# First hand-scheduled raw Bass kernel for a ViT tower: patch embedding with layernorm, ALiBi causal attention, and a fake-quantised gated FFN

A Trainium2 kernel in raw Bass, reviewed for correctness before it was run.

## The reference

~~~python
import numpy as np
import jax
import jax.numpy as jnp
def _softmax(x, axis=-1):
    return jax.nn.softmax(x, axis=axis)
def _gelu(x):
    return jax.nn.gelu(x, approximate=True)
def _silu(x):
    return jax.nn.silu(x)
def _sigmoid(x):
    return jax.nn.sigmoid(x)
def _layernorm(x, axis=-1, eps=1e-05):
    m = jnp.mean(x, axis=axis, keepdims=True)
    v = jnp.var(x, axis=axis, keepdims=True)
    return (x - m) / jnp.sqrt(v + eps)
def _scatter_add(tgt, idx, src, axis=0):
    return tgt.at[idx].add(src)
def _segment_sum(src, seg, n):
    return jax.ops.segment_sum(src, seg, n)
kernel_name = 'mk_vit_tower_postln_d1_tok_img1024_r4_051fca'
def setup_inputs(seed: int=0):
    np.random.seed(seed)
    _w = jnp.asarray
    def _rec_inputs():
        import jax
        import jax.numpy as jnp
        _rk = jax.random.key(seed)
        x = -0.00016672 + 0.999947 * jax.random.normal(jax.random.fold_in(_rk, 1), (16, 3, 96, 96), jnp.float32)
        return x
    x = _rec_inputs()
    def _L0_tok_setup():
        import jax, jax.numpy as jnp
        import numpy as np
        PATCH = 16
        EPS = 1e-05
        def _patchify(x, p):
            B, C, H, W = x.shape
            hp, wp = (H // p, W // p)
            x = x.reshape(B, C, hp, p, wp, p)
            x = x.transpose(0, 2, 4, 1, 3, 5)
            return x.reshape(B, hp * wp, C * p * p)
        key = jax.random.key(seed)
        ks = jax.random.split(key, 6)
        B, C, H = (64, 3, 96)
        E = 256
        P = PATCH
        N = (H // P) ** 2
        D = C * P * P
        x = jax.random.normal(ks[0], (B, C, H, H), dtype=jnp.float32)
        W = jax.random.normal(ks[1], (D, E), dtype=jnp.float32) * (1.0 / np.sqrt(D))
        b = jnp.zeros((E,), dtype=jnp.float32)
        cls_token = jax.random.normal(ks[2], (1, 1, E), dtype=jnp.float32) * 0.02
        pos_embedding = jax.random.normal(ks[3], (1, N + 1, E), dtype=jnp.float32) * 0.02
        gamma = jnp.ones((E,), dtype=jnp.float32)
        beta = jnp.zeros((E,), dtype=jnp.float32)
        return {'x': x, 'W': W, 'b': b, 'cls_token': cls_token, 'pos_embedding': pos_embedding, 'gamma': gamma, 'beta': beta}
    _L0_tok_all = _L0_tok_setup()
    _L0_tok_in = {k: v for k, v in _L0_tok_all.items() if k in ('W', 'b', 'cls_token', 'pos_embedding', 'gamma', 'beta')}
    del _L0_tok_all
    def _L0_attn_setup():
        import math
        import jax, jax.numpy as jnp
        import numpy as np
        def get_alibi_slopes(n_heads: int) -> jnp.ndarray:
            def _pow2_slopes(n):
                i = jnp.arange(1, n + 1, dtype=jnp.float32)
                return jnp.power(2.0, -8.0 * i / n)
            if n_heads & n_heads - 1 == 0:
                return _pow2_slopes(n_heads)
            nearest = 2 ** math.ceil(math.log2(n_heads))
            full = _pow2_slopes(nearest)
            half = nearest // 2
            half_slopes = _pow2_slopes(half)
            extra = full[jnp.arange(half) * 2 + 1]
            return jnp.concatenate([half_slopes, extra])[:n_heads]
        def build_alibi_bias(n_heads: int, T: int, causal: bool=True) -> jnp.ndarray:
            slopes = get_alibi_slopes(n_heads)
            idx = jnp.arange(T)
            rel = jnp.abs(idx[:, None] - idx[None, :]).astype(jnp.float32)
            bias = -slopes[:, None, None] * rel[None]
            if causal:
                future = idx[None, :] > idx[:, None]
                bias = jnp.where(future[None], -jnp.inf, bias)
            return bias
        key = jax.random.key(seed)
        ks = jax.random.split(key, 5)
        B, T, C = (2, 512, 256)
        s = 0.02
        return {'x': jax.random.normal(ks[0], (B, T, C), dtype=jnp.float32), 'Wq': jax.random.normal(ks[1], (C, C), dtype=jnp.float32) * s, 'Wk': jax.random.normal(ks[2], (C, C), dtype=jnp.float32) * s, 'Wv': jax.random.normal(ks[3], (C, C), dtype=jnp.float32) * s, 'Wo': jax.random.normal(ks[4], (C, C), dtype=jnp.float32) * s}
    _L0_attn_all = _L0_attn_setup()
    _L0_attn_in = {k: v for k, v in _L0_attn_all.items() if k in ('Wq', 'Wk', 'Wv', 'Wo')}
    del _L0_attn_all
    def _L0_ffn_setup():
        import jax, jax.numpy as jnp
        import numpy as np
        QMAX = 127.0
        def _ste_round(v):
            return v + jax.lax.stop_gradient(jnp.round(v) - v)
        def _act_fake_quant(x, clip_factor):
            scale = jax.nn.sigmoid(clip_factor) * jnp.max(jnp.abs(x)) / QMAX
            return jnp.clip(_ste_round(x / scale), -QMAX - 1.0, QMAX) * scale
        def _weight_fake_quant(w):
            scale = jnp.max(jnp.abs(w), axis=1, keepdims=True) / QMAX
            return jnp.clip(_ste_round(w / scale), -QMAX - 1.0, QMAX) * scale
        key = jax.random.key(seed)
        k1, k2, k3, k4 = jax.random.split(key, 4)
        B, S, H, I = (8, 2048, 256, 704)
        return {'x': jax.random.normal(k1, (B, S, H), dtype=jnp.float32), 'clip_x': jnp.full((1,), 4.0, dtype=jnp.float32), 'clip_down': jnp.full((1,), 4.0, dtype=jnp.float32), 'w_gate': jax.random.normal(k2, (I, H), dtype=jnp.float32) * 0.02, 'w_up': jax.random.normal(k3, (I, H), dtype=jnp.float32) * 0.02, 'w_down': jax.random.normal(k4, (H, I), dtype=jnp.float32) * 0.02}
    _L0_ffn_all = _L0_ffn_setup()
    _L0_ffn_in = {k: v for k, v in _L0_ffn_all.items() if k in ('clip_x', 'clip_down', 'w_gate', 'w_up', 'w_down')}
    del _L0_ffn_all
    return {'x': x, 'L0_tok_W': _L0_tok_in['W'], 'L0_tok_b': _L0_tok_in['b'], 'L0_tok_cls_token': _L0_tok_in['cls_token'], 'L0_tok_pos_embedding': _L0_tok_in['pos_embedding'], 'L0_tok_gamma': _L0_tok_in['gamma'], 'L0_tok_beta': _L0_tok_in['beta'], 'L0_attn_Wq': _L0_attn_in['Wq'], 'L0_attn_Wk': _L0_attn_in['Wk'], 'L0_attn_Wv': _L0_attn_in['Wv'], 'L0_attn_Wo': _L0_attn_in['Wo'], 'L0_ffn_clip_x': _L0_ffn_in['clip_x'], 'L0_ffn_clip_down': _L0_ffn_in['clip_down'], 'L0_ffn_w_gate': _L0_ffn_in['w_gate'], 'L0_ffn_w_up': _L0_ffn_in['w_up'], 'L0_ffn_w_down': _L0_ffn_in['w_down']}
def reference(x, L0_tok_W, L0_tok_b, L0_tok_cls_token, L0_tok_pos_embedding, L0_tok_gamma, L0_tok_beta, L0_attn_Wq, L0_attn_Wk, L0_attn_Wv, L0_attn_Wo, L0_ffn_clip_x, L0_ffn_clip_down, L0_ffn_w_gate, L0_ffn_w_up, L0_ffn_w_down):
    import jax
    import jax.numpy as jnp
    def _L0_tok_ref(x, W, b, cls_token, pos_embedding, gamma, beta):
        import jax, jax.numpy as jnp
        import numpy as np
        PATCH = 16
        EPS = 1e-05
        def _patchify(x, p):
            B, C, H, W = x.shape
            hp, wp = (H // p, W // p)
            x = x.reshape(B, C, hp, p, wp, p)
            x = x.transpose(0, 2, 4, 1, 3, 5)
            return x.reshape(B, hp * wp, C * p * p)
        B = x.shape[0]
        patches = _patchify(x, PATCH)
        tok = jnp.einsum('bnd,de->bne', patches, W) + b
        cls = jnp.broadcast_to(cls_token, (B, 1, tok.shape[-1]))
        h = jnp.concatenate([cls, tok], axis=1) + pos_embedding
        mu = jnp.mean(h, axis=-1, keepdims=True)
        var = jnp.mean(jnp.square(h - mu), axis=-1, keepdims=True)
        out = (h - mu) * jax.lax.rsqrt(var + EPS) * gamma + beta
        return out
    def _L0_attn_ref(x, Wq, Wk, Wv, Wo):
        import math
        import jax, jax.numpy as jnp
        import numpy as np
        def get_alibi_slopes(n_heads: int) -> jnp.ndarray:
            def _pow2_slopes(n):
                i = jnp.arange(1, n + 1, dtype=jnp.float32)
                return jnp.power(2.0, -8.0 * i / n)
            if n_heads & n_heads - 1 == 0:
                return _pow2_slopes(n_heads)
            nearest = 2 ** math.ceil(math.log2(n_heads))
            full = _pow2_slopes(nearest)
            half = nearest // 2
            half_slopes = _pow2_slopes(half)
            extra = full[jnp.arange(half) * 2 + 1]
            return jnp.concatenate([half_slopes, extra])[:n_heads]
        def build_alibi_bias(n_heads: int, T: int, causal: bool=True) -> jnp.ndarray:
            slopes = get_alibi_slopes(n_heads)
            idx = jnp.arange(T)
            rel = jnp.abs(idx[:, None] - idx[None, :]).astype(jnp.float32)
            bias = -slopes[:, None, None] * rel[None]
            if causal:
                future = idx[None, :] > idx[:, None]
                bias = jnp.where(future[None], -jnp.inf, bias)
            return bias
        B, T, C = x.shape
        H = 16
        D = C // H
        scale = D ** (-0.5)
        def proj_split(W):
            t = jnp.einsum('btc,dc->btd', x, W)
            return t.reshape(B, T, H, D).transpose(0, 2, 1, 3)
        q, k, v = (proj_split(Wq), proj_split(Wk), proj_split(Wv))
        scores = jnp.einsum('bhtd,bhsd->bhts', q, k) * scale
        bias = build_alibi_bias(H, T, causal=True)
        scores = scores + bias[None]
        attn = jax.nn.softmax(scores, axis=-1)
        out = jnp.einsum('bhts,bhsd->bhtd', attn, v)
        out = out.transpose(0, 2, 1, 3).reshape(B, T, C)
        return jnp.einsum('btc,dc->btd', out, Wo)
    def _L0_ffn_ref(x, clip_x, clip_down, w_gate, w_up, w_down):
        import jax, jax.numpy as jnp
        import numpy as np
        QMAX = 127.0
        def _ste_round(v):
            return v + jax.lax.stop_gradient(jnp.round(v) - v)
        def _act_fake_quant(x, clip_factor):
            scale = jax.nn.sigmoid(clip_factor) * jnp.max(jnp.abs(x)) / QMAX
            return jnp.clip(_ste_round(x / scale), -QMAX - 1.0, QMAX) * scale
        def _weight_fake_quant(w):
            scale = jnp.max(jnp.abs(w), axis=1, keepdims=True) / QMAX
            return jnp.clip(_ste_round(w / scale), -QMAX - 1.0, QMAX) * scale
        xq = _act_fake_quant(x, clip_x[0])
        gate = jnp.einsum('bsh,ih->bsi', xq, _weight_fake_quant(w_gate))
        up = jnp.einsum('bsh,ih->bsi', xq, _weight_fake_quant(w_up))
        h = _act_fake_quant(jax.nn.silu(gate) * up, clip_down[0])
        return jnp.einsum('bsi,hi->bsh', h, _weight_fake_quant(w_down))
    h = _L0_tok_ref(x, L0_tok_W, L0_tok_b, L0_tok_cls_token, L0_tok_pos_embedding, L0_tok_gamma, L0_tok_beta)
    h = _layernorm(h + _L0_attn_ref(h, L0_attn_Wq, L0_attn_Wk, L0_attn_Wv, L0_attn_Wo), axis=-1)
    h = _layernorm(h + _L0_ffn_ref(h, L0_ffn_clip_x, L0_ffn_clip_down, L0_ffn_w_gate, L0_ffn_w_up, L0_ffn_w_down), axis=-1)
    return h
_drawn_inputs = setup_inputs
def setup_inputs(seed=0):
    import zlib
    import numpy as np
    out = dict(_drawn_inputs(seed))
    spreads = {'L0_tok_b': (0.0, 0.1), 'L0_tok_gamma': (1.0, 0.2), 'L0_tok_beta': (0.0, 0.1)}
    factors = {'L0_attn_Wq': 8.0, 'L0_attn_Wk': 8.0}
    for name, (base, spread) in spreads.items():
        noise = np.random.default_rng([zlib.crc32(name.encode()), seed]).standard_normal(out[name].shape)
        drawn = base * np.exp(spread * noise) if base else spread * noise
        out[name] = jnp.asarray(drawn.astype(out[name].dtype))
    for name, factor in factors.items():
        out[name] = (out[name] * factor).astype(out[name].dtype)
    return out
~~~

## The kernel

A first version; none has passed the check yet.

The kernel runs the whole network (592 tokens, width 256, 16 heads, FFN width 704) on one core, with every engine's program and all semaphores written by hand. Two images share the 128 partitions during attention. Heads are separated by parity-masked keys on 32-row PE tiles, and a block-masked value matrix with an appended ones column supplies the softmax denominator. The fake quantisation runs as true integers: values are rounded through int8, multiplied as bf16, and rescaled per feature and per column. GpSimd quantises weights while attention runs, and all eight PSUM banks are reused from phase to phase.

~~~python
from contextlib import ExitStack
import concourse.bass as bass
from concourse import mybir
F32 = mybir.dt.float32
BF16 = mybir.dt.bfloat16
I8 = mybir.dt.int8
ALU = mybir.AluOpType
ACT = mybir.ActivationFunctionType
AX = mybir.AxisListType.X
P = 128
B, HP, PATCH, CH = 16, 6, 16, 3
NT = HP * HP + 1
E = 256
KD = CH * PATCH * PATCH // P
TOK = B * NT
TILES = -(-TOK // P)
ROWS = [min(P, TOK - P * t) for t in range(TILES)]
TOKP = TILES * P
EC = E // P
HALF = TOK // 2
H, D = 16, 16
HPC = P // D
RG = 4
PAIRS = B // 2
G = 3
GROUPS = -(-H // G)
GH = [min(G, H - G * g) for g in range(GROUPS)]
DV = D + 1
BANK = 512
OB_GROUPS = 3
OB_HEADS = [G * OB_GROUPS, H - G * OB_GROUPS]
F = 704
FT = -(-F // P)
FTAIL = F - P * (FT - 1)
EPS = 1e-5
QMAX = 127.0
MASKED = -1e30
WB = 8
def build(nc, x_tiles, x_tail, w_tok, pos_rows, pos_select, gamma_cols, beta_cols, gamma_rows,
          beta_rows, w_q, w_k, w_v, w_o, clips, w_gate, w_up, w_down, identity, alibi,
          head_parity, stack_mask, out):
    with ExitStack() as ctx:
        def sb(name, shape, dt=F32):
            return ctx.enter_context(nc.sbuf_tensor(name, shape, dt))
        def ps(name, shape):
            return ctx.enter_context(nc.psum_tensor(name, shape, F32))
        def sem(name):
            return ctx.enter_context(nc.semaphore(name))
        xT = sb("xT", [P, TILES, KD, P])
        wtok = sb("wtok", [P, KD, E])
        posr = sb("posr", [NT + 2, E])
        sel = sb("sel", [NT + 2, TOKP])
        gcol = sb("gcol", [P, EC])
        bcol = sb("bcol", [P, EC])
        grow = sb("grow", [P, E])
        brow = sb("brow", [P, E])
        wq = sb("wq", [P, EC, E])
        wk = sb("wk", [P, EC, E])
        wv = sb("wv", [P, EC, E])
        wo = sb("wo", [P, EC, E])
        clip = sb("clip", [1, 2])
        wg = sb("wg", [P, FT, E])
        wu = sb("wu", [P, FT, E])
        wd = sb("wd", [P, EC, F])
        ident = sb("ident", [P, P])
        identb = sb("identb", [P, P], BF16)
        bias = sb("bias", [P, RG, EC * 2 * NT])
        parity = sb("parity", [P, 2])
        smask = sb("smask", [G * NT, H])
        ones = sb("ones", [1, P])
        n1 = sb("n1", [P, TILES, E])
        hres = sb("hres", [P, TILES, E])
        hT = sb("hT", [P, EC, TOKP])
        qT = sb("qT", [P, EC, TOKP])
        k2 = sb("k2", [P, EC, 2, TOK])
        vT = sb("vT", [P, EC, B, G, NT])
        vbd = sb("vbd", [G * NT, B, H, DV])
        score = sb("score", [P, 2, H, NT])
        shifted = sb("shifted", [P, 2, H, NT])
        prob = sb("prob", [P, 2, H * NT])
        nmax = sb("nmax", [P, 2, H])
        pT = sb("pT", [P, 2, GROUPS, 2, 64])
        rsum = sb("rsum", [P, H])
        attn = sb("attn", [P, 2, E])
        aT = sb("aT", [P, EC, TOKP])
        res1 = sb("res1", [P, TILES, E])
        x2 = sb("x2", [P, TILES, E])
        x2q8 = sb("x2q8", [P, EC, TOKP], I8)
        x2q = sb("x2q", [P, EC, TOKP], BF16)
        sil = sb("sil", [P, 2, 2, HALF])
        hraw = xT[:, :, :, :].rearrange("p t k n -> p (t k n)")[:, 0:FT * TOK].rearrange(
            "p (f a n) -> p f a n", f=FT, a=2)
        hq8 = sb("hq8", [P, FT, TOK], I8)
        hq = k2[:, :, :, :].rearrange("p c e n -> p (c e n)").bitcast(BF16)[:, 0:FT * TOK].rearrange(
            "p (f n) -> p f n", f=FT)
        res2 = sb("res2", [P, TILES, E])
        y = sb("y", [P, TILES, E])
        WT = 2 * FT + EC
        wmax = sb("wmax", [P, WT])
        wscale = sb("wscale", [P, WT])
        winv = sb("winv", [P, WT])
        wgu8 = sb("wgu8", [P, 2 * FT, E], I8)
        wguq = sb("wguq", [P, 2 * FT, E], BF16)
        wd8 = sb("wd8", [P, EC, F], I8)
        wdq = sb("wdq", [P, EC, F], BF16)
        wguT = sb("wguT", [P, EC * 2 * FT, P], BF16)
        wdT = sb("wdT", [P, FT, EC, P], BF16)
        dscale = sb("dscale", [P, E])
        stats = sb("stats", [P, 3, TILES, 6])
        mv = sb("mv", [P, 3, TILES, 2])
        std = sb("std", [P, 3, TILES])
        rstd = sb("rstd", [P, 3, TILES])
        sig = sb("sig", [1, 2])
        amax = sb("amax", [P, 2, 8])
        amaxr = sb("amaxr", [P, 2])
        gscale = sb("gscale", [1, 2, 4])
        ascale = sb("ascale", [P, 2, 2])
        gus = sb("gus", [P, 2 * FT])
        hsc = sb("hsc", [P, FT])
        pA = ps("pA", [P, RG, BANK])
        pB = ps("pB", [P, 2, BANK])
        pC = ps("pC", [P, 2, BANK])
        in_wtok, in_pos, in_q, in_kv, in_cols, in_rows = map(
            sem, ("in_wtok", "in_pos", "in_q", "in_kv", "in_cols", "in_rows"))
        in_x = [sem(f"in_x{t}") for t in range(TILES)]
        in_ident, in_attn, in_wo, in_clip, in_gate, in_up, in_down = map(
            sem, ("in_ident", "in_attn", "in_wo", "in_clip", "in_gate", "in_up", "in_down"))
        pool_const, pool_hres, pool_sub, pool_wq = map(
            sem, ("pool_const", "pool_hres", "pool_sub", "pool_wq"))
        pool_step, pool_ones = sem("pool_step"), sem("pool_ones")
        pe_emb, pe_nT, pe_q, pe_k, pe_v, pe_vr, pe_score, pe_pt, pe_pt2, pe_at, pe_pv = map(
            sem, ("pe_emb", "pe_nT", "pe_q", "pe_k", "pe_v", "pe_vr", "pe_score", "pe_pt", "pe_pt2", "pe_at", "pe_pv"))
        pe_wo, pe_x2t, pe_wt, pe_dsc, pe_gmax, pe_gb, pe_gu, pe_down = map(
            sem, ("pe_wo", "pe_x2t", "pe_wt", "pe_dsc", "pe_gmax", "pe_gb", "pe_gu", "pe_down"))
        dve_step, dve_var, dve_n, dve_k, dve_biased, dve_max, dve_vbd, dve_attn = map(
            sem, ("dve_step", "dve_var", "dve_n", "dve_k", "dve_biased", "dve_max", "dve_vbd", "dve_attn"))
        dve_winv, dve_x2, dve_amax, dve_g, dve_gb, dve_x2q, dve_h, dve_hq, dve_ydq, dve_y = map(
            sem, ("dve_winv", "dve_x2", "dve_amax", "dve_g", "dve_gb", "dve_x2q", "dve_h", "dve_hq", "dve_ydq",
                  "dve_y"))
        dve_dsc, dve_gus, dve_hsc, dve_sig = map(sem, ("dve_dsc", "dve_gus", "dve_hsc", "dve_sig"))
        act_std, act_hT, act_q, act_v, act_exp, act_pt, act_at, act_wt, act_idb, act_sig = map(
            sem, ("act_std", "act_hT", "act_q", "act_v", "act_exp", "act_pt", "act_at", "act_wt", "act_idb",
                  "act_sig"))
        act_x2q8, act_sil, act_hq8 = map(sem, ("act_x2q8", "act_sil", "act_hq8"))
        stored = sem("stored")
        UNITS = [(m, c, th) for th in range(2) for m in "KQV" for c in range(EC)]
        unit_bank = [pC[:, 0], pC[:, 1], pA[:, 2], pA[:, 3]]
        def unit_waits(eng, u):
            m, c, th = UNITS[u]
            n = EC * th + c + 1
            eng.wait_ge({"K": dve_k, "Q": act_q, "V": act_v}[m], n)
        vr_bank = [pB[:, 0], pB[:, 1], pC[:, 0], pC[:, 1]]
        def tok(t):
            return slice(P * t, P * t + ROWS[t])
        def stacked(c, img):
            return vT[:, c, img].rearrange("p r n -> p (r n)")
        def x2T_at(t):
            bank = [pC[:, 0], pC[:, 1], pA[:, 3]][t // 2]
            return bank.rearrange("p (c n) -> p c n", c=EC)[:, :, P * (t % 2):P * (t % 2) + ROWS[t]]
        def gu_bank(t, which, half):
            if t % 2 == 0:
                return pA[:, 2 * which + half]
            return (pB if which == 0 else pC)[:, half]
        block = ctx.enter_context(nc.Block())
        @block.sync
        def _(sp):
            sp.dma_start(wtok[:, 0:KD // 2], w_tok[:, 0:KD // 2]).then_inc(in_wtok, 16)
            sp.dma_start(xT[:, 0], x_tiles[0]).then_inc(in_x[0], 16)
            sp.dma_start(ident[:, :], identity).then_inc(in_ident, 16)
            for t in range(1, TILES - 1):
                sp.dma_start(xT[:, t], x_tiles[t]).then_inc(in_x[t], 16)
            sp.dma_start(xT[:, TILES - 1, :, 0:ROWS[-1]], x_tail).then_inc(in_x[TILES - 1], 16)
            sp.dma_start(wk[:, :, :], w_k).then_inc(in_kv, 16)
            sp.dma_start(wv[:, :, :], w_v).then_inc(in_kv, 16)
            sp.dma_start(grow[:, :], gamma_rows).then_inc(in_rows, 16)
            sp.dma_start(brow[:, :], beta_rows).then_inc(in_rows, 16)
            sp.dma_start(wg[:, :, :], w_gate).then_inc(in_gate, 16)
            sp.dma_start(wd[:, :, :], w_down).then_inc(in_down, 16)
            for t in range(TILES):
                sp.wait_ge(dve_y, t + 1)
                sp.dma_start(out[tok(t), :], y[0:ROWS[t], t, :]).then_inc(stored, 16)
            sp.wait_ge(stored, 16 * TILES)
        @block.gpsimd
        def _(pool):
            nc.gpsimd.memset(ones[:, :], 1.0).then_inc(pool_ones, 1)
            nc.gpsimd.memset(qT[:, :, TOK:TOKP], 0.0).then_inc(pool_const, 1)
            nc.gpsimd.memset(pT[:, :, :, :, :], 1.0).then_inc(pool_const, 1)
            nc.gpsimd.memset(amax[:, :, :], 0.0).then_inc(pool_const, 1)
            pool.wait_ge(in_attn, 48)
            nc.gpsimd.tensor_copy(vbd[:, :, :, D], smask[:, :].unsqueeze(1).to_broadcast([G * NT, B, H])
                                  ).then_inc(pool_const, 1)
            pool.wait_ge(in_rows, 32)
            for t in range(TILES):
                r = ROWS[t]
                pool.wait_ge(dve_n, t + 1)
                nc.gpsimd.tensor_tensor(hres[0:r, t], n1[0:r, t], grow[0:r, :], ALU.mult).then_inc(pool_step, 1)
                pool.wait_ge(pool_step, t + 1)
                nc.gpsimd.tensor_tensor(hres[0:r, t], hres[0:r, t], brow[0:r, :], ALU.add).then_inc(pool_hres, 1)
            steps = [TILES]
            def quantise(w8, w16, src, k):
                nc.gpsimd.tensor_scalar(w8, src, winv[:, k:k + 1], 1.0, ALU.mult, ALU.mult).then_inc(pool_step, 1)
                steps[0] += 1
                pool.wait_ge(pool_step, steps[0])
                nc.gpsimd.tensor_scalar(w16, w8, 1.0, 0.0, ALU.mult, ALU.add).then_inc(pool_wq, 1)
            tiles = list(range(2 * FT + EC))
            for g in range(PAIRS):
                pool.wait_ge(dve_max, g + 1)
                if g >= 2:
                    pool.wait_ge(act_exp, g - 1)
                nc.gpsimd.tensor_tensor(shifted[:, g % 2], score[:, g % 2],
                                        nmax[:, g % 2].unsqueeze(2).to_broadcast([P, H, NT]), ALU.add
                                        ).then_inc(pool_sub, 1)
                for _ in range(2):
                    if tiles:
                        k = tiles.pop(0)
                        if k in (0, FT, 2 * FT):
                            pool.wait_ge(dve_winv, k // FT + 1)
                        if k < 2 * FT:
                            quantise(wgu8[:, k], wguq[:, k], (wg if k < FT else wu)[:, k % FT], k)
                        else:
                            c = k - 2 * FT
                            quantise(wd8[:, c], wdq[:, c], wd[:, c], k)
        @block.scalar
        def _(act):
            act.dma_start(wtok[:, KD // 2:KD], w_tok[:, KD // 2:KD]).then_inc(in_wtok, 16)
            act.dma_start(posr[:, :], pos_rows).then_inc(in_pos, 16)
            act.dma_start(sel[:, :], pos_select).then_inc(in_pos, 16)
            act.dma_start(gcol[:, :], gamma_cols).then_inc(in_cols, 16)
            act.dma_start(bcol[:, :], beta_cols).then_inc(in_cols, 16)
            act.dma_start(parity[:, :], head_parity).then_inc(in_attn, 16)
            act.dma_start(smask[:, :], stack_mask).then_inc(in_attn, 16)
            act.dma_start(bias[:, :, :], alibi).then_inc(in_attn, 16)
            act.dma_start(wq[:, :, :], w_q).then_inc(in_q, 16)
            act.dma_start(clip[:, :], clips).then_inc(in_clip, 16)
            act.dma_start(wo[:, :, :], w_o).then_inc(in_wo, 16)
            act.dma_start(wu[:, :, :], w_up).then_inc(in_up, 16)
            def deviation(ln, t):
                r = ROWS[t]
                act.wait_ge(dve_var, TILES * ln + t + 1)
                nc.scalar.activation(std[0:r, ln, t:t + 1], mv[0:r, ln, t, 1:2], ACT.Sqrt, bias=EPS
                                     ).then_inc(act_std, 1)
            def h_transposed(t):
                for c in range(EC):
                    act.wait_ge(pe_nT, t + 1)
                    nc.scalar.activation(hT[:, c, tok(t)], pB[:, t % 2, P * c:P * c + ROWS[t]], ACT.Identity,
                                         scale=gcol[:, c:c + 1], bias=bcol[:, c:c + 1]).then_inc(act_hT, 1)
            def units(th):
                for c in range(EC):
                    n = EC * th + c
                    act.wait_ge(pe_q, n + 1)
                    if n == 0:
                        act.wait_ge(pool_const, 1)
                    bank = unit_bank[UNITS.index(("Q", c, th)) % 4]
                    nc.scalar.activation(qT[:, c, HALF * th:HALF * (th + 1)], bank[:, 0:HALF], ACT.Copy,
                                         scale=float(D) ** -0.5).then_inc(act_q, 1)
                for c in range(EC):
                    act.wait_ge(pe_v, EC * th + c + 1)
                    bank = unit_bank[UNITS.index(("V", c, th)) % 4]
                    src = bank[:, 0:HALF].rearrange("p (i n) -> p i n", n=NT).unsqueeze(2)
                    nc.scalar.copy(vT[:, c, B // 2 * th:B // 2 * (th + 1)],
                                   src.to_broadcast([P, B // 2, G, NT])).then_inc(act_v, 1)
            act.wait_ge(in_cols, 32)
            for t in range(TILES):
                deviation(0, t)
                if t >= 1:
                    h_transposed(t - 1)
            units(0)
            h_transposed(TILES - 1)
            units(1)
            act.wait_ge(in_clip, 16)
            nc.scalar.activation(sig[:, :], clip[:, :], ACT.Exp, scale=-1.0).then_inc(act_sig, 1)
            act.wait_ge(in_ident, 16)
            nc.scalar.copy(identb[:, :], ident[:, :]).then_inc(act_idb, 1)
            def attn_transposed(g):
                src = pB[:, 1, 2 * P:4 * P].rearrange("p (c i n) -> p c i n", c=EC, i=2)[:, :, :, 0:NT]
                dst = aT[:, :, 2 * NT * g:2 * NT * (g + 1)].rearrange("p c (i n) -> p c i n", i=2)
                nc.scalar.copy(dst, src).then_inc(act_at, 1)
            for g in range(PAIRS):
                act.wait_ge(pool_sub, g + 1)
                if g >= 2:
                    act.wait_ge(pe_pt2, g - 1)
                nc.scalar.activation(prob[:, g % 2, :], shifted[:, g % 2].rearrange("p h k -> p (h k)"),
                                     ACT.Exp).then_inc(act_exp, 1)
                act.wait_ge(pe_pt, g + 1)
                if g == 0:
                    act.wait_ge(pool_const, 2)
                if g >= 2:
                    act.wait_ge(pe_pv, g - 1)
                for b, (g0, g1) in enumerate(((0, 4), (4, 5), (5, 6))):
                    if b == 1:
                        act.wait_ge(pe_pt2, g + 1)
                    rows = NT * GH[g0]
                    src = pB[0:rows, min(b, 1), P * (g0 % 4):P * (g0 % 4) + P * (g1 - g0)]
                    nc.scalar.copy(pT[0:rows, g % 2, g0:g1, :, 0:NT],
                                   src.rearrange("p (g i n) -> p g i n", g=g1 - g0, i=2)[:, :, :, 0:NT]
                                   ).then_inc(act_pt, 1)
                if g >= 1:
                    attn_transposed(g - 1)
            act.wait_ge(pe_at, 1)
            attn_transposed(PAIRS - 1)
            def weights_transposed(b):
                act.wait_ge(pe_wt, b + 1)
                src = pB[:, b % 2].bitcast(BF16)
                n = 2 * FT * EC
                if b < n // WB:
                    dst = wguT[:, WB * b:WB * (b + 1), :].rearrange("p a n -> p (a n)")
                    nc.scalar.copy(dst, src).then_inc(act_wt, 1)
                else:
                    lo = WB * b - n
                    k = min(WB, FT * EC - lo)
                    dst = wdT[:, lo // EC:(lo + k) // EC].rearrange("p f c n -> p (f c n)")
                    full = P * (k if lo + k < FT * EC else k - EC)
                    nc.scalar.copy(dst[:, 0:full], src[:, 0:full]).then_inc(act_wt, 1)
                    if full < P * k:
                        nc.scalar.copy(dst[0:FTAIL, full:P * k], src[0:FTAIL, full:P * k]).then_inc(act_wt, 1)
            for t in range(TILES):
                deviation(1, t)
                weights_transposed(t)
            act.wait_ge(dve_gb, 1)
            for b in range(3):
                n = sum(ROWS[2 * b:2 * b + 2])
                act.wait_ge(pe_x2t, min(2 * b + 2, TILES))
                src = [pC[:, 0], pC[:, 1], pA[:, 3]][b].rearrange("p (c n) -> p c n", c=EC)[:, :, 0:n]
                nc.scalar.activation(x2q8[:, :, 2 * P * b:2 * P * b + n], src, ACT.Identity,
                                     scale=ascale[:, 0, 1:2]).then_inc(act_x2q8, 1)
            act.wait_ge(dve_gus, 1)
            for t in range(FT):
                act.wait_ge(pe_gu, t + 1)
                if t >= 2:
                    act.wait_ge(dve_h, 2 * (t - 1))
                src = pA[:, 0:2, 0:HALF] if t % 2 == 0 else pB[:, :, 0:HALF]
                nc.scalar.activation(sil[:, t % 2], src, ACT.Silu, scale=gus[:, t:t + 1]).then_inc(act_sil, 1)
            act.wait_ge(dve_hsc, 1)
            for t in range(0, FT, 2):
                nc.scalar.activation(hq8[:, t, :], hraw[:, t].rearrange("p a n -> p (a n)"), ACT.Identity,
                                     scale=hsc[:, t:t + 1]).then_inc(act_hq8, 1)
            for t in range(TILES):
                deviation(2, t)
        @block.vector
        def _(dve):
            count = [0]
            def then(ins):
                count[0] += 1
                ins.then_inc(dve_step, 1)
                dve.wait_ge(dve_step, count[0])
            def variance(ln, t, src):
                r = ROWS[t]
                then(nc.vector.bn_stats(stats[0:r, ln, t, :], src))
                nc.vector.bn_aggr(mv[0:r, ln, t, :], stats[0:r, ln, t, :]).then_inc(dve_var, 1)
            def normalise(ln, t, dst, src):
                r = ROWS[t]
                dve.wait_ge(act_std, TILES * ln + t + 1)
                then(nc.vector.reciprocal(rstd[0:r, ln, t:t + 1], std[0:r, ln, t:t + 1]))
                return nc.vector.tensor_scalar(dst, src, mv[0:r, ln, t, 0:1], rstd[0:r, ln, t:t + 1],
                                               ALU.subtract, ALU.mult)
            for t in range(TILES):
                r = ROWS[t]
                dve.wait_ge(pe_emb, t + 1)
                variance(0, t, pA[0:r, t % 2, 0:E])
                normalise(0, t, n1[0:r, t], pA[0:r, t % 2, 0:E]).then_inc(dve_n, 1)
            dve.wait_ge(in_attn, 48)
            for th in range(2):
                for c in range(EC):
                    dve.wait_ge(pe_k, EC * th + c + 1)
                    bank = unit_bank[UNITS.index(("K", c, th)) % 4]
                    for e in range(2):
                        ins = nc.vector.tensor_scalar(k2[:, c, e, HALF * th:HALF * (th + 1)], bank[:, 0:HALF],
                                                      parity[:, e:e + 1], None, ALU.mult)
                    ins.then_inc(dve_k, 1)
            def biased(g):
                dve.wait_ge(pe_score, g + 1)
                if g >= 2:
                    dve.wait_ge(pool_sub, g - 1)
                nc.vector.tensor_tensor(
                    score[:, g % 2].rearrange("p (c r e) k -> p r c (e k)", c=EC, r=RG),
                    pA[:, :, 0:EC * 2 * NT].rearrange("p r (c x) -> p r c x", c=EC),
                    bias[:, :, :].rearrange("p r (c x) -> p r c x", c=EC), ALU.add).then_inc(dve_biased, 1)
                dve.wait_ge(dve_biased, g + 1)
                nc.vector.tensor_reduce(nmax[:, g % 2], score[:, g % 2], AX, ALU.max, negate=True
                                        ).then_inc(dve_max, 1)
            def values(img):
                dve.wait_ge(pe_vr, img + 1)
                nc.vector.tensor_tensor(vbd[:, img, :, 0:D],
                                        vr_bank[img % 4][0:G * NT, 0:E].rearrange("p (h f) -> p h f", h=H),
                                        smask[:, :].unsqueeze(2).to_broadcast([G * NT, H, D]), ALU.mult
                                        ).then_inc(dve_vbd, 1)
            def attended(g):
                dve.wait_ge(pe_pv, g + 1)
                if g >= 2:
                    dve.wait_ge(pe_pt2, g)
                for b in range(2):
                    nh, h0 = OB_HEADS[b], b * OB_HEADS[0]
                    for i in range(2):
                        rows = slice(64 * i, 64 * i + 64)
                        o = pC[rows, b, nh * DV * i:nh * DV * (i + 1)].rearrange("p (h f) -> p h f", h=nh)
                        rs = rsum[rows, h0:h0 + nh]
                        then(nc.vector.reciprocal(rs, o[:, :, D]))
                        ins = nc.vector.tensor_tensor(
                            attn[rows, g % 2, D * h0:D * (h0 + nh)].rearrange("p (h f) -> p h f", h=nh),
                            o[:, :, 0:D], rs.unsqueeze(2).to_broadcast([64, nh, D]), ALU.mult)
                        ins.then_inc(dve_attn, 1)
            def weight_scales(k0, k1, w):
                then(nc.vector.tensor_reduce(wmax[:, k0:k1], w, AX, ALU.max, apply_absolute_value=True))
                then(nc.vector.tensor_scalar(wscale[:, k0:k1], wmax[:, k0:k1], 1.0 / QMAX, None, ALU.mult))
                nc.vector.reciprocal(winv[:, k0:k1], wscale[:, k0:k1]).then_inc(dve_winv, 1)
            biased(0)
            for img in range(4):
                values(img)
            biased(1)
            for img in range(4, B):
                values(img)
            dve.wait_ge(act_sig, 1)
            then(nc.vector.tensor_scalar(sig[:, :], sig[:, :], 1.0, None, ALU.add))
            nc.vector.reciprocal(sig[:, :], sig[:, :]).then_inc(dve_sig, 1)
            for g in range(PAIRS):
                if g + 2 < PAIRS:
                    biased(g + 2)
                if g == 0:
                    dve.wait_ge(in_gate, 16)
                    weight_scales(0, FT, wg[:, :, :])
                if g == 1:
                    dve.wait_ge(in_up, 16)
                    weight_scales(FT, 2 * FT, wu[:, :, :])
                if g == 2:
                    dve.wait_ge(in_down, 16)
                    weight_scales(2 * FT, WT, wd[:, :, :])
                attended(g)
            dve.wait_ge(pool_hres, TILES)
            dve.wait_ge(pool_const, 3)
            def after_attention(t):
                r = ROWS[t]
                dve.wait_ge(pe_wo, t + 1)
                then(nc.vector.tensor_tensor(res1[0:r, t], pA[0:r, t % 3, 0:E], hres[0:r, t], ALU.add))
                variance(1, t, res1[0:r, t])
            def x2_tile(t):
                r = ROWS[t]
                normalise(1, t, x2[0:r, t], res1[0:r, t]).then_inc(dve_x2, 1)
                dve.wait_ge(dve_x2, t + 1)
                nc.vector.tensor_reduce(amax[0:r, 0, t:t + 1], x2[0:r, t], AX, ALU.max, apply_absolute_value=True
                                        ).then_inc(dve_step, 1)
                count[0] += 1
            after_attention(0)
            for t in range(TILES):
                if t + 1 < TILES:
                    after_attention(t + 1)
                x2_tile(t)
            dve.wait_ge(pe_dsc, 1)
            nc.vector.tensor_copy(dscale[:, :], pA[:, 0, 0:E]).then_inc(dve_dsc, 1)
            def activation_scale(s, n):
                dve.wait_ge(dve_step, count[0])
                nc.vector.tensor_reduce(amaxr[:, s:s + 1], amax[:, s, 0:n], AX, ALU.max).then_inc(dve_amax, 1)
                dve.wait_ge(pe_gmax, s + 1)
                then(nc.vector.tensor_reduce(gscale[:, s, 2:3], pA[0:1, 1 + s, 0:P], AX, ALU.max))
                if s == 0:
                    dve.wait_ge(dve_sig, 1)
                then(nc.vector.tensor_scalar(gscale[:, s, 0:1], gscale[:, s, 2:3], sig[:, s:s + 1], 1.0 / QMAX,
                                             ALU.mult, ALU.mult))
                nc.vector.reciprocal(gscale[:, s, 1:2], gscale[:, s, 0:1]).then_inc(dve_g, 1)
                dve.wait_ge(pe_gb, s + 1)
                nc.vector.tensor_copy(ascale[:, s, :], pA[:, 1 + s, 0:2]).then_inc(dve_gb, 1)
            activation_scale(0, TILES)
            dve.wait_ge(dve_gb, 1)
            nc.vector.tensor_scalar(gus[:, :], wscale[:, 0:2 * FT], ascale[:, 0, 0:1], None, ALU.mult
                                    ).then_inc(dve_gus, 1)
            for b in range(3):
                lo, n = 2 * P * b, sum(ROWS[2 * b:2 * b + 2])
                dve.wait_ge(act_x2q8, b + 1)
                nc.vector.tensor_copy(x2q[:, :, lo:lo + n], x2q8[:, :, lo:lo + n]).then_inc(dve_x2q, 1)
            for t in range(FT):
                dve.wait_ge(act_sil, t + 1)
                up = pA[:, 2:4, 0:HALF] if t % 2 == 0 else pC[:, :, 0:HALF]
                nc.vector.tensor_tensor(hraw[:, t], sil[:, t % 2], up, ALU.mult).then_inc(dve_h, 1)
                dve.wait_ge(dve_h, 2 * t + 1)
                nc.vector.tensor_reduce(amax[:, 1, t:t + 1], hraw[:, t].rearrange("p a n -> p (a n)"), AX,
                                        ALU.max, apply_absolute_value=True).then_inc(dve_h, 1)
            dve.wait_ge(dve_h, 2 * FT)
            then(nc.vector.tensor_tensor(amax[:, 1, 0:FT], amax[:, 1, 0:FT], gus[:, FT:2 * FT], ALU.mult))
            activation_scale(1, FT)
            dve.wait_ge(dve_gb, 2)
            nc.vector.tensor_scalar(hsc[:, :], gus[:, FT:2 * FT], ascale[:, 1, 1:2], None, ALU.mult
                                    ).then_inc(dve_hsc, 1)
            dve.wait_ge(dve_hsc, 1)
            for t in range(1, FT, 2):
                then(nc.vector.tensor_scalar(hq8[:, t, :], hraw[:, t].rearrange("p a n -> p (a n)"),
                                             hsc[:, t:t + 1], None, ALU.mult))
                dve.wait_ge(act_hq8, (t + 1) // 2)
                for u in (t - 1, t):
                    nc.vector.tensor_copy(hq[:, u, :], hq8[:, u, :]).then_inc(dve_hq, 1)
            def after_ffn(t):
                r = ROWS[t]
                dve.wait_ge(pe_down, t + 1)
                nc.vector.scalar_tensor_tensor(res2[0:r, t], pA[0:r, t % 4, 0:E], ascale[0:r, 1, 0:1],
                                               dscale[0:r, :], ALU.mult, ALU.mult).then_inc(dve_ydq, 1)
                dve.wait_ge(dve_ydq, t + 1)
                then(nc.vector.tensor_tensor(res2[0:r, t], res2[0:r, t], x2[0:r, t], ALU.add))
                variance(2, t, res2[0:r, t])
            after_ffn(0)
            for t in range(TILES):
                if t + 1 < TILES:
                    after_ffn(t + 1)
                r = ROWS[t]
                normalise(2, t, y[0:r, t], res2[0:r, t]).then_inc(dve_y, 1)
        @block.tensor
        def _(pe):
            def embed(t):
                r = ROWS[t]
                o = pA[0:r, t % 2, 0:E]
                if t >= 2:
                    pe.wait_ge(dve_n, t - 1)
                pe.wait_ge(in_x[t], 16)
                for k in range(KD):
                    pe.matmul(o, xT[:, t, k, 0:r], wtok[:, k, :], start=(k == 0), stop=False)
                pe.matmul(o, sel[:, tok(t)], posr[:, :], start=False, stop=True).then_inc(pe_emb, 1)
            def n_transposed(t):
                r = ROWS[t]
                pe.wait_ge(dve_n, t + 1)
                if t >= 2:
                    pe.wait_ge(act_hT, EC * (t - 1))
                for c in range(EC):
                    ins = pe.transpose(pB[:, t % 2, P * c:P * c + r], n1[0:r, t, P * c:P * (c + 1)], ident[0:r, 0:r])
                ins.then_inc(pe_nT, 1)
            def project(th):
                pe.wait_ge(act_hT, EC * (3 if th == 0 else TILES))
                for u, (m, c, uh) in enumerate(UNITS):
                    if uh != th:
                        continue
                    if u >= 4:
                        unit_waits(pe, u - 4)
                    if u == 0:
                        pe.wait_ge(in_kv, 32)
                        pe.wait_ge(in_q, 16)
                    w = {"K": wk, "Q": wq, "V": wv}[m]
                    for k in range(EC):
                        ins = pe.matmul(unit_bank[u % 4][:, 0:HALF], w[:, k, P * c:P * (c + 1)],
                                        hT[:, k, HALF * th:HALF * (th + 1)], start=(k == 0), stop=(k == EC - 1))
                    ins.then_inc({"K": pe_k, "Q": pe_q, "V": pe_v}[m], 1)
            def scores(g):
                if g >= 1:
                    pe.wait_ge(dve_biased, g)
                for c in range(EC):
                    for i in range(2):
                        t0 = NT * (2 * g + i)
                        for r in range(RG):
                            rows = slice(32 * r, 32 * r + 32)
                            ins = pe.matmul(pA[64 * i:64 * i + 64, r, 2 * NT * c:2 * NT * (c + 1)],
                                            qT[rows, c, t0:t0 + 64], k2[rows, c, :, t0:t0 + NT],
                                            start=True, stop=True)
                ins.then_inc(pe_score, 1)
            def values_stacked(img):
                if img >= 4:
                    pe.wait_ge(dve_vbd, img - 3)
                for c in range(EC):
                    ins = pe.transpose(vr_bank[img % 4][0:G * NT, P * c:P * (c + 1)], stacked(c, img), ident[:, :])
                ins.then_inc(pe_vr, 1)
            def probabilities_transposed(g):
                pe.wait_ge(act_exp, g + 1)
                if g == 0:
                    pe.wait_ge(dve_vbd, B - 2)
                else:
                    pe.wait_ge(act_pt, 3 * g - 2)
                for k in range(4):
                    pt_group(g, k)
            def pt_group(g, k):
                n = NT * GH[k]
                ins = pe.transpose(pB[0:n, k // 4, P * (k % 4):P * (k % 4) + P],
                                   prob[:, g % 2, NT * G * k:NT * G * k + n], ident[:, :])
                if k == 3:
                    ins.then_inc(pe_pt, 1)
                if g == 0 and k == GROUPS - 1:
                    ins.then_inc(pe_pt2, 1)
            def second_bank(g):
                if g >= 2:
                    pe.wait_ge(act_at, g - 1)
                elif g == 1:
                    pe.wait_ge(act_pt, 3)
                for k in range(4, GROUPS):
                    pt_group(g, k)
                if g >= 1:
                    attention_transposed(g - 1)
            def attention_transposed(g):
                pe.wait_ge(dve_attn, 4 * (g + 1))
                if g == PAIRS - 1:
                    pe.wait_ge(act_at, g)
                for c in range(EC):
                    ins = pe.transpose(pB[:, 1, P * (2 + c):P * (3 + c)], attn[:, g % 2, P * c:P * (c + 1)],
                                       ident[:, :])
                ins.then_inc(pe_pt2 if g < PAIRS - 1 else pe_at, 1)
            def weighted_values(g):
                if g == 0:
                    pe.wait_ge(dve_vbd, B)
                    pe.wait_ge(pool_const, 4)
                else:
                    pe.wait_ge(dve_attn, 4 * g)
                for k in range(GROUPS):
                    pe.wait_ge(act_pt, 3 * g + (1, 1, 1, 1, 2, 3)[k])
                    b, n = k // OB_GROUPS, NT * GH[k]
                    at, w = G * DV * (k % OB_GROUPS), DV * GH[k]
                    o = pC[:, b, 0:2 * OB_HEADS[b] * DV].rearrange("p (i x) -> p i x", i=2)[:, :, at:at + w]
                    v = vbd[0:n, 2 * g:2 * g + 2, G * k:G * k + GH[k], :].rearrange("p i h f -> p i (h f)")
                    ins = pe.matmul(o, pT[0:n, g % 2, k].rearrange("p i n -> p (i n)"), v, start=True, stop=True)
                ins.then_inc(pe_pv, 1)
            pe.wait_ge(in_wtok, 32)
            pe.wait_ge(in_pos, 32)
            embed(0)
            pe.wait_ge(in_ident, 16)
            for t in range(1, TILES):
                embed(t)
                n_transposed(t - 1)
            project(0)
            n_transposed(TILES - 1)
            project(1)
            pe.wait_ge(act_q, 2 * EC)
            pe.wait_ge(dve_k, 2 * EC)
            pe.wait_ge(act_v, 2 * EC)
            scores(0)
            for img in range(4):
                values_stacked(img)
            scores(1)
            for img in range(4, B):
                values_stacked(img)
            for g in range(PAIRS):
                probabilities_transposed(g)
                if g + 2 < PAIRS:
                    scores(g + 2)
                second_bank(g)
                weighted_values(g)
            attention_transposed(PAIRS - 1)
            def output_projection(t):
                r = ROWS[t]
                if t == 0:
                    pe.wait_ge(in_wo, 16)
                    pe.wait_ge(act_at, PAIRS)
                    pe.wait_ge(dve_biased, PAIRS)
                if t >= 3:
                    pe.wait_ge(dve_step_at_wo[t - 3][0], dve_step_at_wo[t - 3][1])
                for c in range(EC):
                    ins = pe.matmul(pA[0:r, t % 3, 0:E], aT[:, c, tok(t)], wo[:, c, :], start=(c == 0),
                                    stop=(c == EC - 1))
                ins.then_inc(pe_wo, 1)
            dve_step_at_wo = [(dve_var, TILES + t + 1) for t in range(TILES)]
            def weights_transposed(b):
                if b == 0:
                    pe.wait_ge(act_idb, 1)
                    pe.wait_ge(act_at, PAIRS)
                    pe.wait_ge(pool_wq, WT)
                if b >= 2:
                    pe.wait_ge(act_wt, b - 1)
                bank = pB[:, b % 2].bitcast(BF16)
                n = 2 * FT * EC
                for j in range(WB * b, min(WB * (b + 1), n + FT * EC)):
                    dst = bank[:, P * (j % WB):P * (j % WB + 1)]
                    if j < n:
                        c, k = j // (2 * FT), j % (2 * FT)
                        ins = pe.transpose(dst, wguq[:, k, P * c:P * (c + 1)], identb[:, :])
                    else:
                        f, c = (j - n) // EC, (j - n) % EC
                        m = P if f < FT - 1 else FTAIL
                        ins = pe.transpose(dst[0:m], wdq[:, c, P * f:P * f + m], identb[:, :])
                ins.then_inc(pe_wt, 1)
            def x2_transposed(t):
                r = ROWS[t]
                pe.wait_ge(dve_x2, t + 1)
                if t == 0:
                    pe.wait_ge(dve_attn, 4 * PAIRS)
                for c in range(EC):
                    ins = pe.transpose(x2T_at(t)[:, c], x2[0:r, t, P * c:P * (c + 1)], ident[0:r, 0:r])
                ins.then_inc(pe_x2t, 1)
            for t in range(3):
                output_projection(t)
            weights_transposed(0)
            for t in range(3, TILES):
                output_projection(t)
                weights_transposed(t - 2)
            for t in range(3, TILES):
                weights_transposed(t)
            for t in range(TILES):
                x2_transposed(t)
            pe.wait_ge(dve_var, 2 * TILES)
            for c in range(EC):
                ins = pe.matmul(pA[:, 0, P * c:P * (c + 1)],
                                wscale[:, 2 * FT + c:2 * FT + c + 1].to_broadcast([P, P]), ident[:, :],
                                start=True, stop=True)
            ins.then_inc(pe_dsc, 1)
            def spread_scale(s):
                pe.wait_ge(dve_amax, s + 1)
                pe.matmul(pA[0:1, 1 + s, 0:P], amaxr[:, s:s + 1], ident[:, :], start=True, stop=True
                          ).then_inc(pe_gmax, 1)
                pe.wait_ge(dve_g, s + 1)
                pe.matmul(pA[:, 1 + s, 0:2], ones[:, :], gscale[:, s, 0:2], start=True, stop=True
                          ).then_inc(pe_gb, 1)
            pe.wait_ge(pool_ones, 1)
            spread_scale(0)
            pe.wait_ge(dve_dsc, 1)
            pe.wait_ge(dve_gb, 1)
            pe.wait_ge(dve_x2q, 3)
            pe.wait_ge(act_wt, TILES + 1)
            for t in range(FT):
                if t >= 2:
                    pe.wait_ge(act_sil, t - 1)
                    pe.wait_ge(dve_h, 2 * (t - 2) + 1)
                for which in range(2):
                    for half in range(2):
                        for c in range(EC):
                            ins = pe.matmul(gu_bank(t, which, half)[:, 0:HALF],
                                            wguT[:, 2 * FT * c + FT * which + t, :],
                                            x2q[:, c, HALF * half:HALF * (half + 1)],
                                            start=(c == 0), stop=(c == EC - 1))
                ins.then_inc(pe_gu, 1)
            pe.wait_ge(act_sil, FT)
            pe.wait_ge(dve_h, 2 * FT)
            spread_scale(1)
            pe.wait_ge(dve_gb, 2)
            for t in range(TILES):
                r = ROWS[t]
                if t >= 4:
                    pe.wait_ge(dve_ydq, t - 3)
                for f in range(FT):
                    if t == 0:
                        pe.wait_ge(dve_hq, f + 1)
                    m = P if f < FT - 1 else FTAIL
                    ins = pe.matmul(pA[0:r, t % 4, 0:E], hq[0:m, f, tok(t)],
                                    wdT[0:m, f].rearrange("p c n -> p (c n)"), start=(f == 0), stop=(f == FT - 1))
                ins.then_inc(pe_down, 1)
def chunked(a, n):
    return a.reshape(-1, P, n).transpose(1, 0, 2)
def layouts(x, W, b, cls, pos, gamma, beta, Wq, Wk, Wv, Wo, clip_x, clip_down, w_gate, w_up, w_down):
    import numpy as np
    patches = x.reshape(B, CH, HP, PATCH, HP, PATCH).transpose(0, 2, 4, 1, 3, 5).reshape(B, NT - 1, KD * P)
    tokens = np.zeros((B, NT, KD * P), np.float32)
    tokens[:, 1:] = patches
    xt = tokens.reshape(TOK, KD * P).T.reshape(KD, P, TOK).transpose(1, 0, 2)
    full = TOK // P
    x_tiles = xt[:, :, :full * P].reshape(P, KD, full, P).transpose(2, 0, 1, 3)
    select = np.zeros((NT + 2, TOKP), np.float32)
    for t in range(TOK):
        select[t % NT, t] = 1
        select[NT if t % NT else NT + 1, t] = 1
    slopes = np.power(np.float32(2.0), np.float32(-8.0) * np.arange(1, H + 1, dtype=np.float32) / np.float32(H))
    rel = np.abs(np.arange(NT)[:, None] - np.arange(NT)[None, :]).astype(np.float32)
    bias = -slopes[:, None, None] * rel[None]
    bias = np.where(np.arange(NT)[None, None, :] > np.arange(NT)[None, :, None], np.float32(MASKED), bias)
    bias = bias.reshape(EC, RG, 2, NT, NT).transpose(3, 1, 0, 2, 4).reshape(NT, RG, EC * 2 * NT)
    alibi = np.zeros((2, 64, RG, EC * 2 * NT), np.float32)
    alibi[:, :NT] = bias
    parity = np.zeros((P, 2), np.float32)
    parity[np.arange(P), (np.arange(P) // D) % 2] = 1
    stack = np.zeros((G, NT, H), np.float32)
    for h in range(H):
        stack[h % G, :, h] = 1
    def ffn_rows(w):
        return chunked(np.concatenate([w, w[:FT * P - F]]), E)
    return {
        "x_tiles": x_tiles, "x_tail": xt[:, :, full * P:], "w_tok": chunked(W, E),
        "pos_rows": np.concatenate([pos[0], b[None], cls[0]]), "pos_select": select,
        "gamma_cols": gamma.reshape(EC, P).T, "beta_cols": beta.reshape(EC, P).T,
        "gamma_rows": np.broadcast_to(gamma, (P, E)), "beta_rows": np.broadcast_to(beta, (P, E)),
        "w_q": chunked(Wq.T, E), "w_k": chunked(Wk.T, E), "w_v": chunked(Wv.T, E), "w_o": chunked(Wo.T, E),
        "clips": np.stack([clip_x, clip_down], 1), "w_gate": ffn_rows(w_gate), "w_up": ffn_rows(w_up),
        "w_down": chunked(w_down, F), "identity": np.eye(P, dtype=np.float32),
        "alibi": alibi.reshape(P, RG, EC * 2 * NT), "head_parity": parity,
        "stack_mask": stack.reshape(G * NT, H),
    }
def kernel(x, L0_tok_W, L0_tok_b, L0_tok_cls_token, L0_tok_pos_embedding, L0_tok_gamma, L0_tok_beta,
           L0_attn_Wq, L0_attn_Wk, L0_attn_Wv, L0_attn_Wo, L0_ffn_clip_x, L0_ffn_clip_down,
           L0_ffn_w_gate, L0_ffn_w_up, L0_ffn_w_down):
    import numpy as np
    import concourse.bacc as bacc
    from concourse.bass_utils import run_bass_kernel_spmd
    laid = layouts(*(np.asarray(a) for a in (
        x, L0_tok_W, L0_tok_b, L0_tok_cls_token, L0_tok_pos_embedding, L0_tok_gamma, L0_tok_beta,
        L0_attn_Wq, L0_attn_Wk, L0_attn_Wv, L0_attn_Wo, L0_ffn_clip_x, L0_ffn_clip_down,
        L0_ffn_w_gate, L0_ffn_w_up, L0_ffn_w_down)))
    nc = bacc.Bacc("TRN2", target_bir_lowering=False, num_devices=1)
    arrays, args = {}, {}
    for name, a in laid.items():
        arrays[name] = np.ascontiguousarray(a)
        args[name] = nc.dram_tensor(name, a.shape, mybir.dt.from_np(a.dtype), kind="ExternalInput").ap()
    args["out"] = nc.dram_tensor("out", (TOK, E), F32, kind="ExternalOutput").ap()
    build(nc, **args)
    r = run_bass_kernel_spmd(nc, [arrays], core_ids=[0])
    return r.results[0]["out"].reshape(B, NT, E)
~~~

## The check

The check is the build for the chip, then a run in the instruction-level simulator with its race detector on. The run must end, and the outputs must be finite and agree with the reference within bounds. The ways it can end:

A. it passes
B. a data race: two accesses to the same memory (SBUF, PSUM or DRAM) that nothing orders, a PSUM bank conflict among them
C. a semaphore race: a wait that different increments can meet, or an increment or clear that is not ordered with a wait and can change what the wait sees
D. deadlock or hang: instructions wait on each other for ever, whether the build finds the cycle, the simulator stops, or the run times out
E. NaN or inf turns up in an output or on the way
F. wrong values: finite, but they differ from the reference by more than the check allows
G. a read of memory that was never written or still holds another tile's data, or an access out of bounds
H. the build refuses the kernel: no space, an operand or instruction that the hardware rules do not allow, or a check of the builder such as low-precision accumulation
I. the chip stops the program with an error

## The review, before the run

**Space.** The SBUF tensors sum to about 203.5 kB per partition, against roughly 208 KiB (212,992 B) usable. `pA`, `pB` and `pC` take 4+2+2 PSUM banks, which is all eight. About 80 semaphores are used.

**Embedding and LN0.** `embed(t)` reuses bank `t % 2` after `dve_n >= t-1`, which follows both DVE reads. `n_transposed` reuses `pB[t%2]` after `act_hT >= EC*(t-1)`. `project(0)` needs tokens 0..295 and waits for three tiles (0..383). Safe.

**Projection banks.** The twelve units rotate over `pC0,pC1,pA2,pA3`. `unit_waits(pe, u - 4)` waits on the correct consumer, for example unit 10 on `dve_k >= 3`. No cycle: ACT runs `units(0)` before `h_transposed(4)`, and PE runs `project(0)` before the matching transpose.

**Scores.** `qT[rows, c, t0:t0+64]` reaches column 618, and columns 592..639 are zeroed by Pool. PE is ordered behind that memset through `pool_const`, then `act_q`. Row group r writes only bank r, so two row tiles never share a bank. All 128 partitions that `biased` reads are written. Its 3-D free pattern matches h = 8c+2r+e.

**Attention pipeline.** `pe_pt2` equals g+1 after `second_bank(g)`.
- `prob[g%2]` is rewritten after `pe_pt2 >= g-1`.
- `pB0` is rewritten after `act_pt >= 3g-2`, the first copy of g-1.
- `pB1` is rewritten after `act_at >= g-1`. ACT issues that increment after the g-1 copies.
- `pT[g%2]` waits for `pe_pv >= g-1`. `pC` waits for `dve_attn >= 4*g`, with four increments per pair.
- `attn[g%2]` waits for `pe_pt2 >= g`.

Unwritten `pT` columns hold 1.0, so unused rows have a nonzero denominator. Masked scores of -1e30 become exp 0.

**Interleaved writes.** Pool writes `vbd[:, :, :, D]` while DVE writes `0:D`, with no order between them. The bytes are disjoint, and PE waits for both (`pool_const, 4` and `dve_vbd, B`). Only a coarse range detector would object.

**Weight path.** Pool's 16 slots cover 14 tiles. `dve_winv` is needed at k=0, 6, 12, and DVE posts it at g=0, 1, 2, before Pool can block it. The 36 transposes make five batches. `act_wt` gets 1+1+1+1+2 = 6, matching `TILES + 1`. Tail rows 64..127 of `wdT[:, 5]` are neither written nor read.

**FFN banks.** Before gate/up, PE holds `dve_dsc`, `dve_gb`, `dve_x2q >= 3` and `act_wt >= 6`, which frees all eight banks. Reuse at t waits for `act_sil >= t-1` and `dve_h >= 2(t-2)+1`. `sil` reuse waits for `dve_h >= 2(t-1)`. In the down projection, t=4 reuses `pA0` after `dve_ydq >= 1`.

**Aliases.** `hraw` needs 14,208 of `xT`'s 15,360 B. `hq` needs 7,104 of `k2`'s 9,472 B. Earlier readers are finished through the PE chain.

**Same-engine reads after writes.** `then()` or an explicit wait separates each one, or a round trip through another engine does. `dscale` is written by DVE and read much later, ordered through `dve_dsc`, PE, ACT and `act_sil`.

**Semaphores.** Multi-DMA semaphores are waited only at their totals (32, 48, 80). No compute semaphore has two producing engines.

**Uninitialised reads.** `amax` tail rows are zeroed and waited for. `bias` and `parity` are full. Padded gate/up rows duplicate real rows, so maxima are unaffected.

**Numerics.** The int8 values multiply exactly in bf16 with fp32 accumulation. The largest activation maps to about 127/0.982 = 129.3, so the cast must saturate to match `clip`. The FFN contribution is roughly 0.03 beside a unit residual, so a reciprocal-induced rounding flip is small.

**Least trust.** Builder acceptance is least certain:
- the float `bias=EPS` on `ACT.Sqrt`;
- the 2-D [64,74] score output against a [32,2,37] moving operand;
- the 32×64 PE tiles at partition 96.

The Trainium skill's ScalarE activation-LUT page allows an immediate bias. Its TensorE page allows tile starts of 0/32/64/96. After those comes the saturating int8 cast.

Chances: A 0.60, B 0.08, C 0.02, D 0.03, E 0.01, F 0.07, G 0.03, H 0.15, I 0.01.

Forecast: A.

## The result

The version passed the check.

## Why

The one result is a pass, so the build, the race detector and the numeric comparison all accepted this version. No earlier try and no run with a part left out is shown. The explanation below is read from the code, and every broken variant in it is not run.

**Handing PSUM from values to probabilities.** The value transposes of the sixteen images rotate over `pB0,pB1,pC0,pC1`.
- Images 12 and 13 are the last users of `pB0` and `pB1`. `pe.wait_ge(dve_vbd, B - 2)` asks for 14 increments and so covers both.
- `second_bank(0)` has no wait of its own and depends on that one.
- `weighted_values(0)` waits for all 16 before it touches `pC`.
- With `B - 4`, DVE could still be reading either `pB` bank while PE wrote it (not run).

**One bank with two jobs.** `pB1` holds probability groups 4 and 5 in columns 0..255 and the transposed attention in columns 256..511.
- From pair 1 on, `pe_pt2` is raised only after `attention_transposed(g-1)`. ACT therefore starts reading the bank after all of PE's writes there in that trip.
- In the other direction `pe.wait_ge(act_at, g - 1)` guards reuse. `attn_transposed(g-2)` is issued after the three copies of pair g-1, so one wait covers every ACT read.
- The same program order gives a second guard. ACT issues the `Exp` of pair g after `attn_transposed(g-2)`, so `pe.wait_ge(act_exp, g + 1)` in `probabilities_transposed(g)` already follows that read, and the `act_at` wait may be redundant (not run).

**Row tiles.** The Trainium skill's PSUM page says different row tiles may not access one bank at the same time. The score matmuls write `pA[64 * i:64 * i + 64, r, ...]` from `qT[rows, c, ...]`, so row group r has bank r to itself. Each is a complete `start=True, stop=True` matmul, so clearing written-bits in the bank loses no partial sum.

**Bytes that no real token fills.** `qT` columns 592..639 are zeroed, because the last image reads up to column 618. `pT` is set to 1.0 and ACT overwrites only `0:NT`. Without that fill, the matmul would read columns 37..63 as memory that was never written (not run). `amax` is zeroed because the last token tile has 80 rows.

**Cross-engine loop.** Pool can block on `dve_winv` at tiles 0, 6 and 12, which fall in pairs 0, 3 and 6. It posts `pool_sub` for the pair first. DVE posts the three scales in its trips 0, 1 and 2, so no cycle forms.

**Rescaling.** The integer products carry per-row scales in `gus` and per-column scales in `dscale`. Multiplying `wscale` broadcast by the identity gives out[m, n] = wscale[n], which is the column scale the output needs. Padded gate and up rows copy real rows and cannot raise the maximum.

**What stays open.** The pass does not show which waits are needed, since several may be implied by others. It also does not prove the int8 cast at the ends. With sigmoid(4) ≈ 0.982 the largest value maps to about 129.3, and only values above about 98.6 % of the maximum pass 127.5. Few elements test that case, and the comparison bounds are not printed.

## On a chip

A simulator pass leaves open how the chip rounds and saturates the float-to-int8 writes on ScalarE, VectorE and GpSimd; nothing shown states that. The Trainium skill's ScalarE activation-LUT page measures `exp` off by up to 165 ULP and `sqrt` by up to 58 in [1,2), which matters most where a value sits near a rounding boundary of the quantiser.

## The review in hindsight

The forecast was right. What decided it was working through the reuse of each PSUM bank with its threshold. "`pB1` is rewritten after `act_at >= g-1`. ACT issues that increment after the g-1 copies." is a step that closes the hardest bank, because it uses ACT's program order to let one semaphore cover two kinds of read. The count "1+1+1+1+2 = 6, matching `TILES + 1`" and the placing of the `dve_winv` waits closed two more candidates for a hang.

There is one real gap. The review says the cast "must saturate to match `clip`" and then weighs no error but a rounding flip. A wrapped value would change sign at nearly full size, which is a much larger error than a flip of one step. The review gave neither a size for that case nor a source for the cast's behaviour, so it stayed an assumption, though the review did list it among the places of least trust.

The 0.15 on a build refusal was spent on operand forms that the build accepted. The review had page support for the immediate bias and for a tile start of 96, and none for the shape mismatch it named.

## What to carry to other kernels

When PSUM banks pass from one phase to the next, list the last reader of each bank and check that a wait ahead of the new phase's first write to that bank reaches that reader's increment, including for writes that carry no wait of their own. Where one bank serves two purposes, make the reader's signal come after all writes to the bank, not only the columns it reads, because PSUM collisions go by bank and quadrant. Matmuls on different row tiles that may run together need different banks or quadrants. A narrowing cast used as a clip deserves its own size estimate, because a pass with few elements at the limit says little about it.
